# Pacing of the GpSimd row gathers in the third layer with filler memsets between bursts

A Trainium2 kernel in raw Bass, reviewed for correctness before it was run.

## The reference

~~~python
import numpy as np
import jax
import jax.numpy as jnp
def _softmax(x, axis=-1):
    return jax.nn.softmax(x, axis=axis)
def _gelu(x):
    return jax.nn.gelu(x, approximate=True)
def _silu(x):
    return jax.nn.silu(x)
def _sigmoid(x):
    return jax.nn.sigmoid(x)
def _layernorm(x, axis=-1, eps=1e-5):
    m = jnp.mean(x, axis=axis, keepdims=True)
    v = jnp.var(x, axis=axis, keepdims=True)
    return (x - m) / jnp.sqrt(v + eps)
def _scatter_add(tgt, idx, src, axis=0):
    return tgt.at[idx].add(src)
def _segment_sum(src, seg, n):
    return jax.ops.segment_sum(src, seg, n)
kernel_name = 'mk_adj_preln_d4_adj_128_d39bb3'
def setup_inputs(seed: int = 0):
    np.random.seed(seed)
    _w = jnp.asarray
    def _rec_inputs():
        import jax
        import jax.numpy as jnp
        _gk = jax.random.key(seed)
        x = -0.000929 + 1 * jax.random.normal(jax.random.fold_in(_gk, 1), (8192, 128), jnp.float32)
        _a = jax.random.bernoulli(jax.random.fold_in(_gk, 2), 0.000976562, (8192, 8192))
        _a = jnp.logical_or(_a, jnp.eye(8192, dtype=bool))
        _af = _a.astype(jnp.float32)
        _af = _af * jax.random.uniform(jax.random.fold_in(_gk, 3), (8192, 8192), jnp.float32, 0.05, 1)
        adj = _af
        return x, adj
    x, adj = _rec_inputs()
    def _L0_gnn_setup():
        import jax, jax.numpy as jnp
        import numpy as np
        N = 8192
        H = 128
        key = jax.random.key(seed)
        k_x, k_A, k_W = jax.random.split(key, 3)
        x = jax.random.normal(k_x, (N, H), dtype=jnp.float32)
        A = jax.random.uniform(k_A, (N, N), dtype=jnp.float32)
        alpha = jnp.array([0.5], dtype=jnp.float32)
        bound = 1.0 / np.sqrt(H)
        W = jax.random.uniform(k_W, (H, H), dtype=jnp.float32, minval=-bound, maxval=bound)
        b = jnp.zeros((H,), dtype=jnp.float32)
        t = jnp.zeros((1,), dtype=jnp.float32)
        return {'t': t, 'x': x, 'A': A, 'alpha': alpha, 'W': W, 'b': b}
    _L0_gnn_all = _L0_gnn_setup()
    _L0_gnn_in = {k: v for k, v in _L0_gnn_all.items() if k in ('t', 'alpha', 'W', 'b', )}
    del _L0_gnn_all
    def _L1_gnn_setup():
        import jax, jax.numpy as jnp
        import numpy as np
        EPS = 1e-05
        MIN_NORM = 1e-15
        def _norm(x):
            return jnp.maximum(jnp.linalg.norm(x, axis=-1, keepdims=True), MIN_NORM)
        def _artanh(x):
            return jnp.arctanh(jnp.clip(x, -1.0 + EPS, 1.0 - EPS))
        def expmap0(u):
            un = _norm(u)
            return jnp.tanh(un) * u / un
        def logmap0(y):
            yn = _norm(y)
            return _artanh(yn) * y / yn
        def mobius_matvec(W, x):
            mx = x @ W
            xn = _norm(x)
            mxn = _norm(mx)
            res = jnp.tanh(mxn / xn * _artanh(xn)) * mx / mxn
            zero = jnp.all(mx == 0.0, axis=-1, keepdims=True)
            return jnp.where(zero, 0.0, res)
        def mobius_scalar_mul(r, x):
            xn = _norm(x)
            return jnp.tanh(r * _artanh(xn)) * x / xn
        def _clamp_abs(x, eps=1e-10):
            return jnp.where(x >= 0.0, jnp.maximum(x, eps), jnp.minimum(x, -eps))
        key = jax.random.key(seed)
        k1, k2, k3 = jax.random.split(key, 3)
        N, D_IN, D_OUT = (8192, 128, 128)
        AVG_DEG = 64.0
        v = 0.1 * jax.random.normal(k1, (N, D_IN), dtype=jnp.float32)
        X = expmap0(v)
        mask = (jax.random.uniform(k2, (N, N)) < AVG_DEG / N).astype(jnp.float32)
        mask = mask + jnp.eye(N, dtype=jnp.float32)
        A_hat = mask / mask.sum(-1, keepdims=True)
        W = jax.random.uniform(k3, (D_IN, D_OUT), dtype=jnp.float32)
        return {'X': X, 'A_hat': A_hat, 'W': W}
    _L1_gnn_all = _L1_gnn_setup()
    _L1_gnn_in = {k: v for k, v in _L1_gnn_all.items() if k in ('W', )}
    del _L1_gnn_all
    def _L2_gnn_setup():
        import jax, jax.numpy as jnp
        import numpy as np
        N = 16384
        IN_F = 128
        OUT_F = 128
        TOP_K = 32
        key = jax.random.key(seed)
        kx, ka, kw, kb = jax.random.split(key, 4)
        x = jax.random.normal(kx, (N, IN_F), dtype=jnp.float32)
        adj = jax.random.uniform(ka, (N, N), dtype=jnp.float32)
        W = jax.random.normal(kw, (OUT_F, IN_F), dtype=jnp.float32) * (1.0 / np.sqrt(IN_F))
        b = jax.random.normal(kb, (OUT_F,), dtype=jnp.float32) * 0.01
        return {'x': x, 'adj': adj, 'W': W, 'b': b, 'top_k': TOP_K}
    _L2_gnn_all = _L2_gnn_setup()
    _L2_gnn_in = {k: v for k, v in _L2_gnn_all.items() if k in ('W', 'b', )}
    del _L2_gnn_all
    def _L3_gnn_setup():
        import jax, jax.numpy as jnp
        import numpy as np
        N = 8192
        DIN = 128
        DOUT = 128
        EPS = 1e-07
        GAMMA_MAX = 10000000.0
        def _mobius_scalar_mul(r, x):
            n = jnp.linalg.norm(x, axis=-1, keepdims=True)
            n_safe = jnp.clip(n, EPS, 1.0 - EPS)
            return jnp.tanh(r * jnp.arctanh(n_safe)) * x / n_safe
        def _logmap0(x):
            n = jnp.linalg.norm(x, axis=-1, keepdims=True)
            n_safe = jnp.clip(n, EPS, 1.0 - EPS)
            return jnp.arctanh(n_safe) * x / n_safe
        def _expmap0(v):
            n = jnp.linalg.norm(v, axis=-1, keepdims=True)
            n_safe = jnp.maximum(n, EPS)
            return jnp.tanh(n_safe) * v / n_safe
        key = jax.random.key(seed)
        k1, k2, k3, k4 = jax.random.split(key, 4)
        x = 0.01 * jax.random.normal(k1, (N, DIN), dtype=jnp.float32)
        adj = (jax.random.uniform(k2, (N, N)) < 0.004).astype(jnp.float32)
        W = 0.05 * jax.random.normal(k3, (DIN, DOUT), dtype=jnp.float32)
        b = 0.05 * jax.random.normal(k4, (DOUT,), dtype=jnp.float32)
        return {'x': x, 'adj': adj, 'W': W, 'b': b}
    _L3_gnn_all = _L3_gnn_setup()
    _L3_gnn_in = {k: v for k, v in _L3_gnn_all.items() if k in ('W', 'b', )}
    del _L3_gnn_all
    return {
        "x": x,
        "adj": adj,
        "L0_gnn_t": _L0_gnn_in["t"],
        "L0_gnn_alpha": _L0_gnn_in["alpha"],
        "L0_gnn_W": _L0_gnn_in["W"],
        "L0_gnn_b": _L0_gnn_in["b"],
        "L1_gnn_W": _L1_gnn_in["W"],
        "L2_gnn_W": _L2_gnn_in["W"],
        "L2_gnn_b": _L2_gnn_in["b"],
        "L3_gnn_W": _L3_gnn_in["W"],
        "L3_gnn_b": _L3_gnn_in["b"],
    }
def reference(x, adj, L0_gnn_t, L0_gnn_alpha, L0_gnn_W, L0_gnn_b, L1_gnn_W, L2_gnn_W, L2_gnn_b, L3_gnn_W, L3_gnn_b):
    import jax
    import jax.numpy as jnp
    def _L0_gnn_ref(t, x, A, alpha, W, b):
        import jax, jax.numpy as jnp
        import numpy as np
        N = 8192
        H = 128
        a = alpha[0]
        A_prime = a * A
        diag = jnp.diagonal(A_prime) + (1.0 - a)
        A_prime = A_prime.at[jnp.arange(N), jnp.arange(N)].set(diag)
        out_degree = A_prime.sum(axis=1)
        inv_deg = jnp.where(out_degree == 0.0, 0.0, 1.0 / out_degree)
        x = inv_deg[:, None] * A_prime @ x
        x = x @ W.T + b
        return jax.nn.relu(x)
    def _L1_gnn_ref(X, A_hat, W):
        import jax, jax.numpy as jnp
        import numpy as np
        EPS = 1e-05
        MIN_NORM = 1e-15
        def _norm(x):
            return jnp.maximum(jnp.linalg.norm(x, axis=-1, keepdims=True), MIN_NORM)
        def _artanh(x):
            return jnp.arctanh(jnp.clip(x, -1.0 + EPS, 1.0 - EPS))
        def expmap0(u):
            un = _norm(u)
            return jnp.tanh(un) * u / un
        def logmap0(y):
            yn = _norm(y)
            return _artanh(yn) * y / yn
        def mobius_matvec(W, x):
            mx = x @ W
            xn = _norm(x)
            mxn = _norm(mx)
            res = jnp.tanh(mxn / xn * _artanh(xn)) * mx / mxn
            zero = jnp.all(mx == 0.0, axis=-1, keepdims=True)
            return jnp.where(zero, 0.0, res)
        def mobius_scalar_mul(r, x):
            xn = _norm(x)
            return jnp.tanh(r * _artanh(xn)) * x / xn
        def _clamp_abs(x, eps=1e-10):
            return jnp.where(x >= 0.0, jnp.maximum(x, eps), jnp.minimum(x, -eps))
        XW = mobius_matvec(W, X)
        sq = jnp.sum(XW * XW, axis=-1, keepdims=True)
        gamma = 2.0 / jnp.maximum(1.0 - sq, EPS)
        nominator = A_hat @ (gamma * XW)
        denominator = _clamp_abs(A_hat @ (gamma - 1.0))
        two_mean = nominator / denominator
        m = mobius_scalar_mul(0.5, two_mean)
        r = A_hat.sum(-1, keepdims=True)
        AXW = mobius_scalar_mul(r, m)
        return expmap0(jax.nn.relu(logmap0(AXW)))
    def _L2_gnn_ref(x, adj, W, b, top_k):
        import jax, jax.numpy as jnp
        import numpy as np
        N = 16384
        IN_F = 128
        OUT_F = 128
        TOP_K = 32
        h = jnp.einsum('ni,oi->no', x, W) + b
        _, topk_idx = jax.lax.top_k(adj, top_k)
        h_agg = jnp.max(h[topk_idx], axis=1)
        return h_agg
    def _L3_gnn_ref(x, adj, W, b):
        import jax, jax.numpy as jnp
        import numpy as np
        N = 8192
        DIN = 128
        DOUT = 128
        EPS = 1e-07
        GAMMA_MAX = 10000000.0
        def _mobius_scalar_mul(r, x):
            n = jnp.linalg.norm(x, axis=-1, keepdims=True)
            n_safe = jnp.clip(n, EPS, 1.0 - EPS)
            return jnp.tanh(r * jnp.arctanh(n_safe)) * x / n_safe
        def _logmap0(x):
            n = jnp.linalg.norm(x, axis=-1, keepdims=True)
            n_safe = jnp.clip(n, EPS, 1.0 - EPS)
            return jnp.arctanh(n_safe) * x / n_safe
        def _expmap0(v):
            n = jnp.linalg.norm(v, axis=-1, keepdims=True)
            n_safe = jnp.maximum(n, EPS)
            return jnp.tanh(n_safe) * v / n_safe
        n = adj.shape[0]
        a = jnp.eye(n, dtype=adj.dtype) + adj
        D = 1.0 / jnp.sqrt(jnp.sum(a, axis=1))
        a = a * D[:, None] * D[None, :]
        r2 = jnp.sum(x * x, axis=-1, keepdims=True)
        gamma = jnp.minimum(2.0 / (1.0 - r2), GAMMA_MAX)
        num = a * gamma
        den = jnp.sum(a * (gamma - 1.0), axis=-1, keepdims=True)
        coef = num / den
        aggr = coef @ x
        aggr = _mobius_scalar_mul(0.5, aggr)
        u = _logmap0(aggr)
        y = jax.nn.relu(u @ W + b)
        return _expmap0(y)
    h = jnp.maximum(_layernorm(x, axis=-1), 0.0)
    x = x + _L0_gnn_ref(L0_gnn_t, h, adj, L0_gnn_alpha, L0_gnn_W, L0_gnn_b)
    h = jnp.maximum(_layernorm(x, axis=-1), 0.0)
    x = x + _L1_gnn_ref(h, adj, L1_gnn_W)
    h = jnp.maximum(_layernorm(x, axis=-1), 0.0)
    x = x + _L2_gnn_ref(h, adj, L2_gnn_W, L2_gnn_b, 32)
    h = jnp.maximum(_layernorm(x, axis=-1), 0.0)
    x = x + _L3_gnn_ref(h, adj, L3_gnn_W, L3_gnn_b)
    return x
_drawn_inputs = setup_inputs
def setup_inputs(seed=0):
    import zlib
    import numpy as np
    out = dict(_drawn_inputs(seed))
    spreads = {'L0_gnn_b': (0.0, 0.1)}
    factors = {'L1_gnn_W': 64.0, 'L2_gnn_b': 8.0, 'L3_gnn_W': 57.505, 'L3_gnn_b': 3.605}
    for name, (base, spread) in spreads.items():
        noise = np.random.default_rng([zlib.crc32(name.encode()), seed]).standard_normal(out[name].shape)
        drawn = base * np.exp(spread * noise) if base else spread * noise
        out[name] = jnp.asarray(drawn.astype(out[name].dtype))
    for name, factor in factors.items():
        out[name] = (out[name] * factor).astype(out[name].dtype)
    return out
~~~

## The kernel before

This version passed the check below.

Parts that the change does not touch are left out, as marked.

~~~python
import concourse.bass as bass
from concourse import mybir
from contextlib import ExitStack
P = 128
TPG = 4
GROUP = TPG * P
PIECE = 512
SLOTS = 4
TOPK = 32
PREFIX = 64
NEAR = 4
ROUNDS_ALL = TOPK // 8
NEAR_OWN, NEAR_POOL = 3, 12
FAR_OWN, FAR_POOL = 6, 22
NEAR_CUTS = [5, 6, 8, NEAR_POOL]
FAR_CUTS = [12, 14, 17, FAR_POOL]
STRIDE = 8320
NAT = 4
CT = 4
SGG = 2
LN_EPS = 1e-5
fp32 = mybir.dt.float32
u32 = mybir.dt.uint32
u16 = mybir.dt.uint16
i32 = mybir.dt.int32
ALU = mybir.AluOpType
ACT = mybir.ActivationFunctionType
AX = mybir.AxisListType
RMAX = bass.bass_isa.ReduceOp.max
FAR_BELOW = -3.0e38
NOT_HERE = -3.0e37
class Steps:
    def __init__(self, engine, semaphore, carrier):
        self.engine, self.semaphore, self.carrier = engine, semaphore, carrier
        self.base, self.turn, self.per, self.k = 0, None, 0, 0
    def value(self, k):
        return self.base + k if self.turn is None else self.turn * self.per + (self.base + k)
    def mark(self, instruction):
        instruction.then_inc(self.semaphore, 1)
        self.k += 1
        return self.k
    def settle(self, k=None, tell=None):
        self.engine.wait_ge(self.semaphore, self.value(self.k if k is None else k))
        if tell is not None:
            self.engine.sem_inc(tell, 1)
        elif self.turn is not None:
            self.engine.sem_inc(self.carrier, 1)
    def link(self, instruction, tell=None):
        self.mark(instruction)
        self.settle(tell=tell)
    def enter(self, turn, per):
        self.base, self.turn, self.per, self.k = self.base + self.k, turn, per, 0
    def leave(self, turns):
        assert self.k == self.per, (self.k, self.per)
        self.base, self.turn, self.k = self.base + turns * self.per, None, 0
def build(nc, x, adj, alpha, w0, b0, w1, w2, b2, w3, b3, out):
    N = x.shape[0]
    NT = N // P
    NG = NT // TPG
    NPC = N // PIECE
    BPP = PIECE // P
    NP = NT // 2
    K4 = NPC // SLOTS
    NSG = NG // SGG
    TSG = TPG * SGG
    SGW = GROUP * SGG
    CHUNKS = NT // CT
    ROW = P + 1
    SPANS = [(0, 3), (3, 6), (6, 8)]
    NEAR_GROUPS = [[], [0], [1, 2, 3], [4, 5, 6], [7, 8, 9], [10, 11, 12], [13, 14, 15], []]
    PREPS = [(0, 3), (3, 6), (6, 9), (9, 12), (12, 16)]
    UNIT_GAP = 12
    PAIRS = NG * NP
    NPIECES = NG * NPC
    NKEY = 3
    KROWS = 2
    GBG = 8
    assert NPC % SLOTS == 0 and CT == BPP == TPG and NSG == 8 and NEAR * PIECE == 2 * SGW
    assert N + PREFIX <= STRIDE and TPG * STRIDE < 65536
    x_v = x.rearrange("(t p) f -> p t f", p=P)
    out_v = out.rearrange("(t p) f -> p t f", p=P)
    adj_v = adj.rearrange("(g r p) (c x) -> g c p r x", p=P, r=TPG, x=PIECE)
    adj_rows = adj.rearrange("(t p) n -> t p n", p=P)
    HEAD = PREFIX + 1
    table = nc.dram_tensor("h_table", (HEAD + N, P), fp32).ap()
    near_table = table[0:HEAD + NEAR * PIECE, :]
    table_v = table[HEAD:HEAD + N, :].rearrange("(t p) f -> p t f", p=P)
    turned = nc.dram_tensor("adj_turned", (NG, NP, P, 2 * GROUP), fp32).ap()
    turned_v = turned.rearrange("(s h) k p (b x) -> s k p b h x", h=SGG, b=2)
    ctx = ExitStack()
    with ctx:
        def sb(name, shape, dt=fp32):
            return ctx.enter_context(nc.sbuf_tensor(name, shape, dt))
        def pb(name, shape):
            return ctx.enter_context(nc.psum_tensor(name, shape, fp32))
        def sem(name):
            return ctx.enter_context(nc.semaphore(name))
        X = sb("X", [P, NT, P])
        HB = sb("HB", [P, NT, ROW])
        H = HB[:, :, 0:P]
        GR = sb("GR", [P, NT, ROW])
        G = GR[:, :, 0:P]
        AGG = H
        D = sb("D", [P, 9 * 1024])
        PIECES = sb("PIECES", [P, max(SLOTS * TPG * PIECE, N)])
        ATS = sb("ATS", [P, NAT, 2 * GROUP])
        AT = [ATS[:, i, :] for i in range(NAT)]
        HT = sb("HT", [P, 2, GROUP])
        agg4 = sb("agg4", [P, TPG, P])
        wnat = agg4[:, 0:2, :]
        iota = sb("iota", [P, PIECE])
        e4 = sb("e4", [P, 2, TPG])
        junk_rows = sb("junk_rows", [P, P])
        ident = sb("ident", [P, P])
        W = [sb(f"W{i}", [P, P]) for i in range(4)]
        bias = sb("bias", [P, 3, P])
        alph = sb("alph", [P, 2])
        IDXN = sb("IDXN", [P, NT, 1 + NEAR_OWN], u16)
        IDXF = sb("IDXF", [P, NT, FAR_OWN], u16)
        POOLN = sb("POOLN", [P, NG, NEAR_POOL], u16)
        POOLF = sb("POOLF", [P, NG, FAR_POOL], u16)
        idx_own = [sb(f"idx_own{i}", [P, TPG * FAR_OWN], u32) for i in range(2)]
        idx_pool = [sb(f"idx_pool{i}", [P, FAR_POOL], u32) for i in range(2)]
        aside = [0]
        def later(n):
            aside[0] += n
            assert aside[0] <= PIECE
            return iota[:, aside[0] - n:aside[0]]
        keep = [later(TPG * FAR_POOL).rearrange("p (r k) -> p r k", r=TPG) for _ in range(2)]
        over = later(5 * FAR_POOL).rearrange("p (a k) -> p a k", a=5)
        fidx_row = later(TOPK)
        OWNM = sb("OWNM", [P, NT])
        own4 = sb("own4", [P, TPG])
        RS = sb("RS", [P, NT])
        DEN = sb("DEN", [P, NT])
        FLAGS = sb("FLAGS", [P, 3, NG])
        CTL = sb("CTL", [1, 4, NT], i32)
        sm = sb("sm", [P, 14, NT])
        DINV = sb("DINV", [P, NT])
        R2 = sb("R2", [P, NT])
        RSP = sb("RSP", [P, NT])
        EPSR = sb("EPSR", [P, NT])
        s4 = sb("s4", [P, 14, TPG])
        f8 = sb("f8", [P, 8])
        fidx = sb("fidx", [P, TOPK], u32)
        pfxn = sb("pfxn", [HEAD, P])
        nothing = sb("nothing", [P, FAR_OWN])
        no_key = sb("no_key", [P, FAR_POOL])
        IDXG = sb("IDXG", [P, NT, TOPK], u16)
        idx_extra = sb("idx_extra", [P, TOPK], u32)
        tsc = sb("tsc", [P, 2, 6])
        eps_col = sb("eps_col", [P, 1])
        pieces = [PIECES[:, i * TPG * PIECE:(i + 1) * TPG * PIECE].rearrange("p (r x) -> p r x", r=TPG)
                  for i in range(SLOTS)]
        slot_v = [PIECES[:, i * 2 * SGW:(i + 1) * 2 * SGW].rearrange("p (b h x) -> p b h x", b=2, h=SGG)
                  for i in range(SLOTS)]
        wide = [PIECES[:, i * 2 * SGW:(i + 1) * 2 * SGW].rearrange("p (b x) -> p b x", b=2) for i in range(SLOTS)]
        SQ = D[:, 0:N].rearrange("p (t f) -> p t f", f=P)
        def slots(first, count):
            return D[:, first * P:(first + count) * P].rearrange("p (k f) -> p k f", f=P)
        OWN_N, OWN_F = TPG * (1 + NEAR_OWN), TPG * FAR_OWN
        near_own = [slots(i * OWN_N, OWN_N) for i in range(2)]
        near_pool = [slots(2 * OWN_N + i * NEAR_POOL, NEAR_POOL) for i in range(2)]
        near_kept = slots(2 * (OWN_N + NEAR_POOL), NEAR_POOL)
        far_own = [slots(i * OWN_F, OWN_F) for i in range(2)]
        far_pool = slots(2 * OWN_F, FAR_POOL)
        extra = slots(0, TOPK)
        pfx = D[:, 71 * P:72 * P].rearrange("p (k f) -> p k f", f=PREFIX)
        FLAGR = D[:, N:N + 3 * NG].rearrange("p (a t) -> p a t", t=NG)
        ctlf = D[0:1, N + 3 * NG:N + 7 * NG].rearrange("p (a t) -> p a t", t=NG)
        flat = ATS[:, :, :].rearrange("p i x -> p (i x)")
        GB = flat.rearrange("p (g r f) -> p g r f", r=TPG, f=P)
        Hc = [flat[:, i * CT * ROW:(i + 1) * CT * ROW].rearrange("p (t f) -> p t f", f=ROW) for i in range(2)]
        far_kept = flat[:, 2 * CT * ROW:2 * CT * ROW + FAR_POOL * P].rearrange("p (k f) -> p k f", f=P)
        gmax, pmax = agg4[:, 0, :], agg4[:, 1, :]
        xc = agg4[:, 2:4, :]
        CW = NPC * 8
        at = [0]
        def part(n):
            at[0] += n
            assert at[0] <= D.shape[1]
            return D[:, at[0] - n:at[0]]
        cand = [part(TPG * CW).rearrange("p (c r e) -> p c r e", r=TPG, e=8) for _ in range(2)]
        cbase = part(TPG * NPC)
        pos = part(TPG * CW).rearrange("p (c r e) -> p c r e", r=TPG, e=8)
        keys = part(TPG * CW).rearrange("p (c r e) -> p c r e", r=TPG, e=8)
        zero = part(TPG * PREFIX).rearrange("p (r k) -> p r k", r=TPG)
        zcum = part(TPG * PREFIX).rearrange("p (r k) -> p r k", r=TPG)
        ones = part(PREFIX)
        top = part(TPG * 16).rearrange("p (r k) -> p r k", r=TPG)
        topd = part(TPG * 16).rearrange("p (r k) -> p r k", r=TPG)
        taken = part(TPG * 16).rearrange("p (r k) -> p r k", r=TPG)
        pooln = part(16)
        poolf = part(24)
        row_base = part(TPG)
        KEY = [part(TPG * PIECE).rearrange("p (r x) -> p r x", r=TPG) for _ in range(NKEY)]
        psT = [pb(f"psT{i}", [P, 2 * GROUP]) for i in range(2)]
        psU = pb("psU", [P, 2 * GROUP])
        psA, psN = psU[:, 0:GROUP], psU[:, GROUP:2 * GROUP]
        psX = pb("psX", [P, GROUP])
        psY = pb("psY", [P, GROUP])
        halves = [psN, psA]
        scratch = [0]
        def narrow(n):
            scratch[0] += n
            assert scratch[0] <= psY.shape[1]
            return psY[:, scratch[0] - n:scratch[0]]
        s4p = narrow(14 * TPG).rearrange("p (k r) -> p k r", r=TPG)
        e4p = narrow(2 * TPG).rearrange("p (k r) -> p k r", r=TPG)
        basep = narrow(TPG * NPC)
        ownp = narrow(TPG)
        smp = narrow(14 * 12).rearrange("p (k t) -> p k t", t=12)
        def sum4(r):
            return (psA, psN)[r // 2][:, (r % 2) * ROW:(r % 2 + 1) * ROW]
        def sum4_rows(h):
            return (psA, psN)[h][:, 0:2 * ROW].rearrange("p (r f) -> p r f", f=ROW)
        junk_tile = junk_rows[:, :]
        banks = [[psT[i][:, 0:GROUP], psT[i][:, GROUP:2 * GROUP], (psA, psN)[i]] for i in range(2)]
        def acc(i, r):
            return banks[i][r // 3][:, (r % 3) * ROW:(r % 3 + 1) * ROW]
        def acc_rows(i, n):
            count = SPANS[n][1] - SPANS[n][0]
            return banks[i][n][:, 0:count * ROW].rearrange("p (r f) -> p r f", f=ROW)
        def opens(r):
            return any(r == first for first, _ in SPANS)
        def closes(r):
            return any(r == end - 1 for _, end in SPANS)
        s_load = sem("s_load")
        s_ident = sem("s_ident")
        ident_ready = sem("ident_ready")
        pick_constants = sem("pick_constants")
        prefix_copied = sem("prefix_copied")
        weights_transposed = sem("weights_transposed")
        carrier = {e: sem(f"carrier_{e}") for e in ("dve", "act", "pe", "sp", "pool")}
        dve_step = sem("dve_step")
        pick_step = sem("pick_step")
        act_step = sem("act_step")
        piece_loaded = [sem(f"piece_loaded{i}") for i in range(SLOTS)]
        pass_ready = sem("pass_ready")
        pair_transposed = sem("pair_transposed")
        pair_copied = sem("pair_copied")
        pair_used = sem("pair_used")
        masked = sem("masked")
        keyed = sem("keyed")
        scanned = sem("scanned")
        agg_copied = sem("agg_copied")
        x_updated = sem("x_updated")
        h1_ready = sem("h1_ready")
        g_ready = sem("g_ready")
        flags_ready = sem("flags_ready")
        flags_reduced = sem("flags_reduced")
        ctl_ready = sem("ctl_ready")
        row_loaded = sem("row_loaded")
        row_used = sem("row_used")
        general_step = sem("general_step")
        for_act = sem("for_act")
        from_act = sem("from_act")
        staged = sem("staged")
        stage_read = sem("stage_read")
        hT_copied = sem("hT_copied")
        projected = sem("projected")
        proj_out = sem("proj_out")
        pair_stored = [sem(f"pair_stored{i}") for i in range(NAT)]
        piece_multiplied = sem("piece_multiplied")
        sg_copied = sem("sg_copied")
        squared = sem("squared")
        sums_squared = sem("sums_squared")
        h2_ready = sem("h2_ready")
        pj_turned = sem("pj_turned")
        pj_copied = sem("pj_copied")
        pj_out = sem("pj_out")
        pj_taken = sem("pj_taken")
        prefix_t = sem("prefix_t")
        prefix_scanned = sem("prefix_scanned")
        prefix_n = sem("prefix_n")
        prefix_ready = sem("prefix_ready")
        head_stored = sem("head_stored")
        table_stored = [sem(f"table_stored{s}") for s in range(NSG)]
        idx_staged = sem("idx_staged")
        near_gathered = [sem(f"near_gathered{i}") for i in range(2)]
        far_own_gathered = [sem(f"far_own_gathered{i}") for i in range(2)]
        far_pool_gathered = sem("far_pool_gathered")
        far_pool_free = sem("far_pool_free")
        pool_kept = sem("pool_kept")
        pool_reduced = sem("pool_reduced")
        merged = sem("merged")
        extra_constants = sem("extra_constants")
        extra_staged = sem("extra_staged")
        extra_gathered = [sem(f"extra_gathered{i}") for i in range(2)]
        extra_reduced = sem("extra_reduced")
        x_ready = sem("x_ready")
        rooted = sem("rooted")
        scaled = sem("scaled")
        tiles_made = sem("tiles_made")
        sums_added = sem("sums_added")
        out_scaled = sem("out_scaled")
        out_taken = sem("out_taken")
        x_done = sem("x_done")
        s_out = sem("s_out")
        block = ctx.enter_context(nc.Block())
        LOADS = 9 * 16
        HALF = [slice(0, NT // 2), slice(NT // 2, NT)]
        UNITS = NG
        STORED = 16 * (PAIRS // NAT)
        def pause(count):
            for _ in range(count):
                yield
        FULL_N = 16 * (OWN_N + NEAR_POOL)
        PIECES_L1 = NSG * NP
        def prep_rows(first, end):
            return sm[:, :, 0:(end - first) * TPG] if end == NG else smp[:, :, 0:(end - first) * TPG]
        def tiles_of(A, g):
            return A[:, bass.ds(g * TPG, TPG)]
        def loaded(q):
            return 16 * (NG * K4 + q // SLOTS + 1)
        @block.sync
        def _(sp):
            sp.dma_start(X[:, :, :], x_v).then_inc(s_load, 16)
            sp.dma_start(wnat[:, 0, :], w0).then_inc(s_load, 16)
            sp.dma_start(wnat[:, 1, :], w2).then_inc(s_load, 16)
            sp.dma_start(W[1][:, :], w1).then_inc(s_load, 16)
            sp.dma_start(W[3][:, :], w3).then_inc(s_load, 16)
            for n, b in enumerate((b0, b2, b3)):
                sp.dma_start(bias[:, n, :], b.partition_broadcast(P)).then_inc(s_load, 16)
            sp.dma_start(alph[:, 0:1], alpha.partition_broadcast(P)).then_inc(s_load, 16)
            def general_rows():
                sp.wait_ge(ctl_ready, 1)
                any_general = sp.value_load(CTL[0:1, 3, 0:1], min_val=0, max_val=1)
                with sp.If(any_general > 0):
                    with sp.Fori(0, NT) as t:
                        general = sp.value_load(CTL[0:1, 2, bass.ds(t, 1)], min_val=0, max_val=1)
                        sp.wait_ge(row_used, t + 1)
                        sp.sem_inc(carrier["sp"], 1)
                        with sp.If(general > 0):
                            sp.dma_start(D[:, 0:N], adj_rows[bass.ds(t, 1), :, :]).then_inc(row_loaded, 16)
                        with sp.Else():
                            sp.dma_start(D[0:16, 0:8], adj_rows[0, 0:16, 0:8]).then_inc(row_loaded, 16)
            def store_pairs(n):
                for K in (2 * n, 2 * n + 1):
                    sp.wait_ge(pair_copied, K + 1)
                    sp.dma_start(turned[K // NP, K % NP, :, :], AT[K % NAT]).then_inc(pair_stored[K % NAT], 16)
            for n in range(NPIECES):
                if n >= SLOTS:
                    store_pairs(n - SLOTS)
                    sp.wait_ge(pair_transposed, 2 * (n - SLOTS + 1))
                    sp.wait_ge(masked, 2 * (n - SLOTS + 1))
                    if (n - SLOTS) % NPC == 0:
                        sp.wait_ge(scanned, 2 * (n - SLOTS) + 1)
                sp.dma_start(pieces[n % SLOTS], adj_v[n // NPC, n % NPC, :, :, :]).then_inc(piece_loaded[n % SLOTS], 16)
            for n in range(NPIECES - SLOTS, NPIECES):
                store_pairs(n)
            def load_wide(q, s, k):
                sp.wait_ge(piece_multiplied, q + 1)
                sp.dma_start(slot_v[q % SLOTS], turned_v[s, k, :, :, :, :]).then_inc(piece_loaded[q % SLOTS], 16)
            sp.wait_ge(pair_transposed, PAIRS)
            sp.wait_ge(masked, 2 * NPIECES)
            for s in range(NSG):
                for i in range(NAT):
                    sp.wait_ge(pair_stored[i], STORED * (s + 1) // NSG)
                for k in range(NP):
                    load_wide(s * NP + k, s, k)
                if s == 0:
                    general_rows()
            for c in range(CHUNKS):
                for s in range(NSG):
                    for kk in range(2):
                        n = (c * NSG + s) * 2 + kk
                        load_wide(PIECES_L1 + n, s, 2 * c + kk)
            for k in range(2):
                sp.wait_ge(x_done, k + 1)
                sp.dma_start(out_v[:, HALF[k], :], X[:, HALF[k], :]).then_inc(s_out, 16)
            sp.wait_ge(s_out, 32)
        @block.gpsimd
        def _(pool):
            pool.memset(ident[:, :], 0.0).then_inc(s_ident, 1)
            pool.wait_ge(s_ident, 1)
            pool.affine_select(out=ident[:, :], in_=ident[:, :], compare_op=ALU.not_equal, fill=1.0,
                               base=0, pattern=[[-1, P]], channel_multiplier=1).then_inc(ident_ready, 1)
            pool.iota(own4[:, :], [[P + STRIDE, TPG]], base=1, channel_multiplier=1,
                      allow_small_or_imprecise_dtypes=True).then_inc(ident_ready, 1)
            pool.iota(iota[:, :], [[1, PIECE]], base=1, channel_multiplier=0,
                      allow_small_or_imprecise_dtypes=True).then_inc(ident_ready, 1)
            pool.memset(nothing[:, :], float(PREFIX)).then_inc(extra_constants, 1)
            pool.memset(IDXG[:, :, :], PREFIX).then_inc(extra_constants, 1)
            pool.memset(no_key[:, :], 0.0).then_inc(extra_constants, 1)
            pool.wait_ge(extra_constants, 3)
            pool.memset(pfxn[PREFIX:HEAD, :], FAR_BELOW).then_inc(extra_constants, 1)
            pool.wait_ge(pass_ready, 1)
            pool.memset(ones, 1.0).then_inc(pick_constants, 1)
            pool.memset(taken, -7.0).then_inc(pick_constants, 1)
            pool.iota(row_base, [[STRIDE, TPG]], base=-PREFIX, channel_multiplier=0,
                      allow_small_or_imprecise_dtypes=True).then_inc(pick_constants, 1)
            pool.iota(cbase, [[PIECE, NPC], [STRIDE, TPG]], base=0, channel_multiplier=0,
                      allow_small_or_imprecise_dtypes=True).then_inc(pick_constants, 1)
            for n in range(NPIECES):
                for r in range(TPG):
                    key = KEY[n % NKEY][:, r, :]
                    if r % KROWS == 0:
                        pool.wait_ge(masked, 2 * n + r // KROWS + 1)
                    pool.tensor_tensor(key, key, iota[:, :], ALU.mult).then_inc(keyed, 1)
            pool.wait_ge(flags_ready, 1)
            pool.partition_all_reduce(FLAGR[:, :, :].rearrange("p a t -> p (a t)"),
                                      FLAGS[:, :, :].rearrange("p a t -> p (a t)"), P, RMAX)\
                .then_inc(flags_reduced, 1)
            def gather(slot, rows, index, done, inc):
                pool.indirect_dma_start(slot, None, rows, bass.IndirectOffsetOnAxis(ap=index, axis=0)).then_inc(done, inc)
            def pool_gathers(ring, rows, index, n, cuts, done):
                def leaf(count):
                    most = ring.shape[1]
                    for k in range(count):
                        share = most * (k + 1) // count - most * k // count
                        gather(ring[:, k, :], rows, index[:, k:k + 1], done, 16 * share)
                if len(cuts) == 1:
                    leaf(cuts[0])
                    return
                with pool.If(n < cuts[0] + 1):
                    leaf(cuts[0])
                with pool.Else():
                    pool_gathers(ring, rows, index, n, cuts[1:], done)
            pool.wait_ge(ctl_ready, 1)
            for s in range(SGG):
                pool.wait_ge(table_stored[s], 16)
            pool.wait_ge(head_stored, 16)
            with pool.Fori(0, NG // 2) as i:
                for par in range(2):
                    n = pool.value_load(CTL[0:1, 0, bass.ds(i * 2 + par, 1)], min_val=1, max_val=NEAR_POOL)
                    pool.wait_ge(idx_staged, i * 2 + (par + 1))
                    pool.sem_inc(carrier["pool"], 1)
                    for k in range(OWN_N):
                        gather(near_own[par][:, k, :], near_table, idx_own[par][:, k:k + 1], near_gathered[par], 16)
                    pool_gathers(near_pool[par], near_table, idx_pool[par], n, NEAR_CUTS, near_gathered[par])
            for s in range(SGG, NSG):
                pool.wait_ge(table_stored[s], 16)
            any_general = pool.value_load(CTL[0:1, 3, 0:1], min_val=0, max_val=1)
            with pool.If(any_general > 0):
                with pool.Fori(0, NT) as t:
                    pool.wait_ge(extra_staged, t + 1)
                    pool.sem_inc(carrier["pool"], 1)
                    for k in range(TOPK):
                        gather(extra[:, k, :], table, idx_extra[:, k:k + 1], extra_gathered[k % 2], 16)
                    for i in range(2):
                        pool.wait_ge(extra_gathered[i], t * (8 * TOPK) + 8 * TOPK)
                        pool.sem_inc(carrier["pool"], 1)
                pool.wait_ge(extra_reduced, NT)
            with pool.Fori(0, NG // 2) as i:
                for par in range(2):
                    n = pool.value_load(CTL[0:1, 1, bass.ds(i * 2 + par, 1)], min_val=1, max_val=FAR_POOL)
                    pool.wait_ge(idx_staged, i * 2 + (NG + par + 1))
                    pool.sem_inc(carrier["pool"], 1)
                    for k in range(OWN_F):
                        gather(far_own[par][:, k, :], table, idx_own[par][:, k:k + 1], far_own_gathered[par], 16)
                    pool.wait_ge(far_pool_free, i * 2 + (par + 1))
                    pool.sem_inc(carrier["pool"], 1)
                    pool_gathers(far_pool, table, idx_pool[par], n, FAR_CUTS, far_pool_gathered)
        @block.tensor
        def _(pe):
            pe.wait_ge(s_load, LOADS)
            pe.wait_ge(ident_ready, 3)
            nc.tensor.transpose(psX[:, 0:P], wnat[:, 0, :], ident[:, :])
            nc.tensor.transpose(psX[:, P:2 * P], wnat[:, 1, :], ident[:, :]).then_inc(weights_transposed, 1)
            def project(n, w):
                with pe.Fori(0, NG // 2) as i:
                    for h in range(2):
                        pe.wait_ge(staged, i * 2 + (n * NG + h + 1))
                        for r in range(TPG):
                            last = nc.tensor.transpose(psT[h][:, r * P:(r + 1) * P],
                                                       AT[h][:, r * P:(r + 1) * P], ident[:, :])
                        last.then_inc(stage_read, 1)
                    for h, ps in enumerate((psX, psY)):
                        pe.wait_ge(hT_copied, i * 2 + (n * NG + h + 1))
                        pe.wait_ge(proj_out, i * 2 + (n * NG + h + 1))
                        for r in range(TPG):
                            last = nc.tensor.matmul(ps[:, r * P:(r + 1) * P],
                                                    AT[h][:, GROUP + r * P:GROUP + (r + 1) * P], W[w][:, :],
                                                    start=True, stop=True)
                        last.then_inc(projected, 1)
            def turn_pair(K):
                n, h = K // 2, K % 2
                if h == 0:
                    pe.wait_ge(piece_loaded[n % SLOTS], 16 * (n // SLOTS + 1))
                if K >= 2:
                    pe.wait_ge(pair_copied, K - 1)
                for b in range(2):
                    x0 = h * 2 * P + b * P
                    for r in range(TPG):
                        last = nc.tensor.transpose(psT[h][:, b * GROUP + r * P:b * GROUP + (r + 1) * P],
                                                   pieces[n % SLOTS][:, r, x0:x0 + P], ident[:, :])
                last.then_inc(pair_transposed, 1)
            def add_pair(K):
                g, k = K // NP, K % NP
                pe.wait_ge(pair_copied, K + 1)
                if g and k == 0:
                    pe.wait_ge(agg_copied, g)
                for b in range(2):
                    j = 2 * k + b
                    for r in range(TPG):
                        last = nc.tensor.matmul(sum4(r), AT[K % NAT][:, b * GROUP + r * P:b * GROUP + (r + 1) * P],
                                                HB[:, j, :], start=(j == 0 and r % 2 == 0),
                                                stop=(j == NT - 1 and r % 2 == 1))
                last.then_inc(pair_used, 1)
            def turn_h1(u, b):
                pe.wait_ge(h1_ready, b + 1)
                if u and b < len(PREPS) - 1:
                    pe.wait_ge(pj_taken, u)
                elif u:
                    pe.wait_ge(pj_copied, u)
                for r in range(TPG):
                    last = nc.tensor.transpose(psX[:, r * P:(r + 1) * P], G[:, u * TPG + r, :], ident[:, :])
                last.then_inc(pj_turned, 1)
            def project_h1(u, b):
                pe.wait_ge(pj_copied, u + 1)
                if u:
                    pe.wait_ge(pj_taken, u)
                for r in range(TPG):
# ... lines 515 to 641 left out
        def _(act):
# ... lines 643 to 664 left out
            def mask(K):
                n, rows = K // 2, slice(K % 2 * KROWS, (K % 2 + 1) * KROWS)
                act.wait_ge(piece_loaded[n % SLOTS], 16 * (n // SLOTS + 1))
                if n >= NKEY:
                    act.wait_ge(scanned, K - 2 * NKEY + 1)
                nc.scalar.activation(KEY[n % NKEY][:, rows, :], pieces[n % SLOTS][:, rows, :], ACT.Sign)\
                    .then_inc(masked, 1)
            def copy_sums(g):
# ... lines 673 to 757 left out
            def l1_rows(s):
# ... lines 759 to 792 left out
                if first == 0:
# ... lines 794 to 798 left out
                    act.wait_ge(extra_constants, 4)
                    nc.scalar.dma_start(table[0:HEAD, :], pfxn[:, :]).then_inc(head_stored, 16)
            def l3_tile(t):
                c, par = t // CT, t % 2
# ... lines 803 to 873 left out
        def _(dve):
# ... lines 875 to 953 left out
            def pick(g):
# ... lines 955 to 991 left out
                pk.mark(v.tensor_scalar(pf, kf, 0.0, None, ALU.is_gt))
                for part_of, to, _ in parts:
                    for r in range(TPG):
                        pk.mark(v.max(top[:, r, to:to + 8], keys[:, part_of, r, :]))
                    pk.settle()
                    yield
                for part_of, to, count in parts:
                    pk.mark(v.tensor_copy(taken[:, :, to:to + count], top[:, :, to:to + count]))
                pk.settle()
                for part_of, to, _ in parts:
                    for r in range(TPG):
                        pk.mark(v.match_replace(keys[:, part_of, r, :], taken[:, r, to:to + 8], keys[:, part_of, r, :], 0.0))
                    pk.settle()
                    yield
# ... lines 1006 to 1070 left out
            def prepare(first, end):
                ts = slice(first * TPG, end * TPG)
                n = (end - first) * TPG
                rows = prep_rows(first, end)
                def T(k):
                    return rows[:, k, :]
                def U(k):
                    return sm[:, k, ts]
# ... lines 1079 to 1102 left out
                y, ys, q, y2, m = T(5), U(1), T(11), U(10), U(9)
                link(v.tensor_scalar(rows[:, 2:4, :], sm[:, 7:9, ts], 1e-15, None, ALU.max))
                mark(v.tensor_scalar(ys, T(2), 1.0 - 1e-5, None, ALU.min))
                link(v.tensor_scalar(y, T(2), 1.0 - 1e-5, None, ALU.min))
# ... lines 1107 to 1180 left out
            def general_form():
                STEPS = 3 * ROUNDS_ALL + 7
# ... lines 1183 to 1211 left out
            def stage_list(q):
# ... lines 1213 to 1217 left out
                own, pooled = (IDXN[:, ts, :], POOLN[:, g, :]) if q < NG else (IDXF[:, ts, :], POOLF[:, g, :])
                held = OWN_N if q < NG else OWN_F
                key, o1, o2, o3, at_row = [over[:, k, 0:count] for k in range(5)]
                mark(v.tensor_copy(idx_own[par][:, 0:held], own.rearrange("p t k -> p (t k)")))
                link(v.tensor_copy(key, pooled))
                for k, o in enumerate((o1, o2, o3)):
# ... lines 1224 to 1227 left out
                link(v.scalar_tensor_tensor(at_row, o3, -float(STRIDE), at_row, ALU.mult, ALU.add))
                mark(v.tensor_scalar(idx_pool[par][:, 0:count], at_row, float(PREFIX), None, ALU.add))
                mark(v.tensor_scalar(keep[par][:, 0, 0:count], o1, NOT_HERE, None, ALU.mult))
                mark(v.tensor_scalar(keep[par][:, 3, 0:count], o3, -NOT_HERE, NOT_HERE, ALU.mult, ALU.add))
# ... lines 1232 to 1235 left out
                settle(tell=idx_staged)
            def pool_max(out, ring, kept, mask, n, cuts, done):
                def leaf(count):
                    if done:
                        dve.wait_ge(pool_reduced, done)
                    v.tensor_tensor(kept[:, 0:count, :], ring[:, 0:count, :],
                                    mask[:, 0:count].unsqueeze(2).to_broadcast([P, count, P]), ALU.add).then_inc(pool_kept, 1)
                    dve.wait_ge(pool_kept, done + 1)
                    v.tensor_reduce(out, kept[:, 0:count, :].rearrange("p k f -> p f k"), AX.X, ALU.max)\
                        .then_inc(pool_reduced, 1)
                if len(cuts) == 1:
                    leaf(cuts[0])
                    return
                with dve.If(n < cuts[0] + 1):
                    leaf(cuts[0])
                with dve.Else():
                    pool_max(out, ring, kept, mask, n, cuts[1:], done)
            def near_group(g):
                par, base = g % 2, GB[:, g % GBG, :, :]
                n = dve.value_load(CTL[0:1, 0, g:g + 1], min_val=1, max_val=NEAR_POOL)
                dve.wait_ge(near_gathered[par], FULL_N * (g // 2 + 1))
                if g == 0:
                    for i in range(NAT):
# ... lines 1259 to 1263 left out
                for r in range(TPG):
                    pool_max(agg4[:, r, :], near_pool[par], near_kept, keep[par][:, r, :], n, NEAR_CUTS, g * TPG + r)
                dve.wait_ge(pool_reduced, (g + 1) * TPG)
                settle()
# ... lines 1268 to 1294 left out
            def far_tile(t):
# ... lines 1296 to 1300 left out
                if r == 0:
                    dve.wait_ge(far_own_gathered[par], 16 * OWN_F * (g // 2 + 1))
                dve.sem_inc(carrier["dve"], 1)
                link(v.tensor_reduce(gmax, far_own[par][:, r * FAR_OWN:(r + 1) * FAR_OWN, :].rearrange("p k f -> p f k"),
                                     AX.X, ALU.max))
                link(v.tensor_tensor(gmax, gmax, AGG[:, t, :], ALU.max))
                if r == 0:
                    dve.wait_ge(far_pool_gathered, 16 * FAR_POOL * (g + 1))
                    dve.sem_inc(carrier["dve"], 1)
                pool_max(pmax, far_pool, far_kept, keep[par][:, r, :], n, FAR_CUTS, NT + t)
                dve.wait_ge(pool_reduced, NT + t + 1)
                dve.sem_inc(carrier["dve"], 1)
# ... lines 1313 to 1513 left out
_INS = ["x", "adj", "L0_gnn_alpha", "L0_gnn_W", "L0_gnn_b", "L1_gnn_W", "L2_gnn_W", "L2_gnn_b", "L3_gnn_W",
        "L3_gnn_b"]
def kernel(**inputs):
# ... lines 1517 to 1521 left out
    for name in _INS:
        a = np.ascontiguousarray(inputs[name])
        arrays[f"in_{name}"] = a
        args.append(nc.dram_tensor(f"in_{name}", a.shape, mybir.dt.from_np(a.dtype), kind="ExternalInput").ap())
    out = nc.dram_tensor("out_x", inputs["x"].shape, mybir.dt.float32, kind="ExternalOutput").ap()
# ... lines 1527 to 1530 left out
~~~

## The change

The change spaces out the indirect row gathers that GpSimd issues for the near and far passes. Before every fifth gather the engine runs four short byte-wide memsets into two 128-column slots of `D` that the gather rings leave free. The gathers then go out in bursts of `BURST`, leaving gaps for other DMA traffic. No gathered data, completion count or consumer is meant to change.

~~~diff
--- before.py
+++ after.py
@@ -14,15 +14,17 @@
 FAR_OWN, FAR_POOL = 6, 22
 NEAR_CUTS = [5, 6, 8, NEAR_POOL]
 FAR_CUTS = [12, 14, 17, FAR_POOL]
 STRIDE = 8320
+BURST = 5
 NAT = 4
 CT = 4
 SGG = 2
 LN_EPS = 1e-5
 fp32 = mybir.dt.float32
 u32 = mybir.dt.uint32
 u16 = mybir.dt.uint16
+u8 = mybir.dt.uint8
 i32 = mybir.dt.int32
 ALU = mybir.AluOpType
 ACT = mybir.ActivationFunctionType
 AX = mybir.AxisListType
@@ -164,8 +166,9 @@
         near_kept = slots(2 * (OWN_N + NEAR_POOL), NEAR_POOL)
         far_own = [slots(i * OWN_F, OWN_F) for i in range(2)]
         far_pool = slots(2 * OWN_F, FAR_POOL)
         extra = slots(0, TOPK)
+        idle = [D[:, k * P:(k + 1) * P].bitcast(u8) for k in (70, 71)] * 2
         pfx = D[:, 71 * P:72 * P].rearrange("p (k f) -> p k f", f=PREFIX)
         FLAGR = D[:, N:N + 3 * NG].rearrange("p (a t) -> p a t", t=NG)
         ctlf = D[0:1, N + 3 * NG:N + 7 * NG].rearrange("p (a t) -> p a t", t=NG)
         flat = ATS[:, :, :].rearrange("p i x -> p (i x)")
@@ -283,8 +286,9 @@
         far_pool_free = sem("far_pool_free")
         pool_kept = sem("pool_kept")
         pool_reduced = sem("pool_reduced")
         merged = sem("merged")
+        rested = sem("rested")
         extra_constants = sem("extra_constants")
         extra_staged = sem("extra_staged")
         extra_gathered = [sem(f"extra_gathered{i}") for i in range(2)]
         extra_reduced = sem("extra_reduced")
@@ -403,21 +407,26 @@
                                       FLAGS[:, :, :].rearrange("p a t -> p (a t)"), P, RMAX)\
                 .then_inc(flags_reduced, 1)
             def gather(slot, rows, index, done, inc):
                 pool.indirect_dma_start(slot, None, rows, bass.IndirectOffsetOnAxis(ap=index, axis=0)).then_inc(done, inc)
-            def pool_gathers(ring, rows, index, n, cuts, done):
+            def rest():
+                for part_of in idle:
+                    pool.memset(part_of, 0).then_inc(rested, 1)
+            def pool_gathers(ring, rows, index, n, cuts, done, held):
                 def leaf(count):
                     most = ring.shape[1]
                     for k in range(count):
+                        if (held + k) % BURST == 0:
+                            rest()
                         share = most * (k + 1) // count - most * k // count
                         gather(ring[:, k, :], rows, index[:, k:k + 1], done, 16 * share)
                 if len(cuts) == 1:
                     leaf(cuts[0])
                     return
                 with pool.If(n < cuts[0] + 1):
                     leaf(cuts[0])
                 with pool.Else():
-                    pool_gathers(ring, rows, index, n, cuts[1:], done)
+                    pool_gathers(ring, rows, index, n, cuts[1:], done, held)
             pool.wait_ge(ctl_ready, 1)
             for s in range(SGG):
                 pool.wait_ge(table_stored[s], 16)
             pool.wait_ge(head_stored, 16)
@@ -426,10 +435,13 @@
                     n = pool.value_load(CTL[0:1, 0, bass.ds(i * 2 + par, 1)], min_val=1, max_val=NEAR_POOL)
                     pool.wait_ge(idx_staged, i * 2 + (par + 1))
                     pool.sem_inc(carrier["pool"], 1)
                     for k in range(OWN_N):
+                        if k % BURST == 0:
+                            rest()
                         gather(near_own[par][:, k, :], near_table, idx_own[par][:, k:k + 1], near_gathered[par], 16)
-                    pool_gathers(near_pool[par], near_table, idx_pool[par], n, NEAR_CUTS, near_gathered[par])
+                    pool_gathers(near_pool[par], near_table, idx_pool[par], n, NEAR_CUTS, near_gathered[par],
+                                 OWN_N)
             for s in range(SGG, NSG):
                 pool.wait_ge(table_stored[s], 16)
             any_general = pool.value_load(CTL[0:1, 3, 0:1], min_val=0, max_val=1)
             with pool.If(any_general > 0):
@@ -447,12 +459,14 @@
                     n = pool.value_load(CTL[0:1, 1, bass.ds(i * 2 + par, 1)], min_val=1, max_val=FAR_POOL)
                     pool.wait_ge(idx_staged, i * 2 + (NG + par + 1))
                     pool.sem_inc(carrier["pool"], 1)
                     for k in range(OWN_F):
+                        if k % BURST == 0:
+                            rest()
                         gather(far_own[par][:, k, :], table, idx_own[par][:, k:k + 1], far_own_gathered[par], 16)
                     pool.wait_ge(far_pool_free, i * 2 + (par + 1))
                     pool.sem_inc(carrier["pool"], 1)
-                    pool_gathers(far_pool, table, idx_pool[par], n, FAR_CUTS, far_pool_gathered)
+                    pool_gathers(far_pool, table, idx_pool[par], n, FAR_CUTS, far_pool_gathered, OWN_F)
         @block.tensor
         def _(pe):
             pe.wait_ge(s_load, LOADS)
             pe.wait_ge(ident_ready, 3)
~~~

## The check

The check is the build for the chip, then a run in the instruction-level simulator with its race detector on. The run must end, and the outputs must be finite and agree with the reference within bounds. The ways it can end:

A. it passes
B. a data race: two accesses to the same memory (SBUF, PSUM or DRAM) that nothing orders, a PSUM bank conflict among them
C. a semaphore race: a wait that different increments can meet, or an increment or clear that is not ordered with a wait and can change what the wait sees
D. deadlock or hang: instructions wait on each other for ever, whether the build finds the cycle, the simulator stops, or the run times out
E. NaN or inf turns up in an output or on the way
F. wrong values: finite, but they differ from the reference by more than the check allows
G. a read of memory that was never written or still holds another tile's data, or an access out of bounds
H. the build refuses the kernel: no space, an operand or instruction that the hardware rules do not allow, or a check of the builder such as low-precision accumulation
I. the chip stops the program with an error

## The review, before the run

The only new memory accesses are writes to `idle`, which is `D[:, 70*P:72*P]`, columns 8960 to 9215. The questions are who else uses those columns and what orders them against GpSimd.

**Ring layout.** `OWN_N` is 16 and `OWN_F` is 24.
- The near buffers take slots 0–31 (`near_own`), 32–55 (`near_pool`) and 56–67 (`near_kept`).
- The far buffers take 0–47 (`far_own`) and 48–69 (`far_pool`).
- `extra` takes 0–31. `SQ` and the general row loads stop at column 8192, which is slot 63.
- `FLAGR` and `ctlf` end at 8304.

Slots 70 and 71 are outside all of these. `D` has 9216 columns, so slot 71 is in bounds.

**Layer 0 scratch.** Summing the `part()` calls gives 2924 columns before `KEY`, and `KEY[2]` covers 7020–9067. Its row 3 (8556–9067) overlaps slot 70. The users are ACT masks, GpSimd multiplies and DVE scans. GpSimd passes `pool.wait_ge(flags_ready, 1)` and `ctl_ready` before the first `rest()`. The existing `FLAGR` write already lands in row 2 of the same `KEY[2]` behind `flags_ready` alone, and that version passed.

**Prefix scratch.** `pfx` is exactly slot 71. It is consumed on the way to `pfxn`, which ACT sends with `.then_inc(head_stored, 16)`. GpSimd waits `pool.wait_ge(head_stored, 16)` before both gather loops. The semaphore names show a chain of scan, transpose and copy, though its middle is in omitted lines. Both loops are later than the last use of `pfx`.

**Counts that consumers wait for.** The `gather` calls and their `share` increments are unchanged.
- Near still delivers 16·(16+12) = 448 per group, which is `FULL_N`.
- Far pool still delivers 16·22 per group in every branch.
- Both callers of `pool_gathers` pass the new `held`, and the recursion forwards it.

**The new semaphore.** `rested` rises by four per rest.
- Near: k = 0, 5, 10, 15, then pool k = 4, 9, so at most 6 rests.
- Far: k = 0, 5, 10, 15, 20, then pool k = 1, 6, 11, 16, 21, so at most 10 rests.
- Over 16 groups that is at most 384 + 640 = 1024 increments.

The count differs between branches, but nothing waits on `rested`. No wait can be met by the wrong increment and none can starve. Existing semaphores reach higher values: `far_pool_gathered` reaches 5632.

**Deadlock.** The memsets wait on nothing. GpSimd only issues its gathers later, and the waits on `idx_staged` and `far_pool_free` keep their values.

**Operands.** The bitcast turns 128 fp32 columns into 512 bytes per partition, and a byte operand may start anywhere in SBUF. The value is integer 0. The file shows no other `bitcast` that changes element size, so a small build risk stays.

**Values.** Nothing reads `idle` during or after the gather loops, so the outputs cannot change.

**Least trusted place.** `idle` is `(70, 71) * 2`, so one rest writes slot 70, then 71, then 70, then 71. Later rests and later trips write them again, with no wait on `rested` anywhere. If the detector wanted a semaphore between two writes of one engine, the first and third memsets would already be a race.

The case for safety is that both writes come from GpSimd over the same partitions. The Trainium skill (GPSIMD Engine Reference) says each core serves the same 16 partitions of every instruction and takes instructions in order. Its hazard is a read of partitions that a different core wrote, and no read exists here. PE also accumulates repeatedly into the same PSUM columns without waits, so repeated writes by one engine are not always refused, though PE may be a special case. Against this, `pool_max` waits on `pool_reduced` before rewriting `kept` on DVE, which may show a stricter detector or only caution. This doubt is not fully closed.

A 0.66, B 0.21, C 0.02, D 0.02, E 0.01, F 0.01, G 0.01, H 0.05, I 0.01.

Forecast: A.

## The result

The version failed with a data race.

~~~text
RaceCondition: Single-core race (core 0)
WRITE(D) without proper synchronization with prior op WRITE(D) which is Pool instruction #1044, but this WRITE is only synchronized with Pool instructions through #1043.
Prior Instruction I-4559 :  PL Memset out=[dt.uint8@D_set+35840:[[36864, 128], [1, 512]]] mode=Const constant=0  update:S[rested]++1
Current Instruction I-4561 :  PL Memset out=[dt.uint8@D_set+35840:[[36864, 128], [1, 512]]] mode=Const constant=0  update:S[rested]++1
~~~

## The repair

A later version passed the same check. Against the failing version:

~~~diff
--- before.py
+++ after.py
@@ -161,19 +161,19 @@
         def slots(first, count):
             return D[:, first * P:(first + count) * P].rearrange("p (k f) -> p k f", f=P)
         OWN_N, OWN_F = TPG * (1 + NEAR_OWN), TPG * FAR_OWN
         near_own = [slots(i * OWN_N, OWN_N) for i in range(2)]
         near_pool = [slots(2 * OWN_N + i * NEAR_POOL, NEAR_POOL) for i in range(2)]
         near_kept = slots(2 * (OWN_N + NEAR_POOL), NEAR_POOL)
         far_own = [slots(i * OWN_F, OWN_F) for i in range(2)]
         far_pool = slots(2 * OWN_F, FAR_POOL)
         extra = slots(0, TOPK)
-        idle = [D[:, k * P:(k + 1) * P].bitcast(u8) for k in (70, 71)] * 2
+        idle = [D[:, k * P:(k + 1) * P].bitcast(u8) for k in (70, 71)]
         pfx = D[:, 71 * P:72 * P].rearrange("p (k f) -> p k f", f=PREFIX)
         FLAGR = D[:, N:N + 3 * NG].rearrange("p (a t) -> p a t", t=NG)
         ctlf = D[0:1, N + 3 * NG:N + 7 * NG].rearrange("p (a t) -> p a t", t=NG)
         flat = ATS[:, :, :].rearrange("p i x -> p (i x)")
         GB = flat.rearrange("p (g r f) -> p g r f", r=TPG, f=P)
         Hc = [flat[:, i * CT * ROW:(i + 1) * CT * ROW].rearrange("p (t f) -> p t f", f=ROW) for i in range(2)]
         far_kept = flat[:, 2 * CT * ROW:2 * CT * ROW + FAR_POOL * P].rearrange("p (k f) -> p k f", f=P)
         gmax, pmax = agg4[:, 0, :], agg4[:, 1, :]
         xc = agg4[:, 2:4, :]
@@ -402,76 +402,85 @@
                     if r % KROWS == 0:
                         pool.wait_ge(masked, 2 * n + r // KROWS + 1)
                     pool.tensor_tensor(key, key, iota[:, :], ALU.mult).then_inc(keyed, 1)
             pool.wait_ge(flags_ready, 1)
             pool.partition_all_reduce(FLAGR[:, :, :].rearrange("p a t -> p (a t)"),
                                       FLAGS[:, :, :].rearrange("p a t -> p (a t)"), P, RMAX)\
                 .then_inc(flags_reduced, 1)
             def gather(slot, rows, index, done, inc):
                 pool.indirect_dma_start(slot, None, rows, bass.IndirectOffsetOnAxis(ap=index, axis=0)).then_inc(done, inc)
-            def rest():
-                for part_of in idle:
-                    pool.memset(part_of, 0).then_inc(rested, 1)
-            def pool_gathers(ring, rows, index, n, cuts, done, held):
+            def rests(first, last):
+                return len([k for k in range(first, last) if k % BURST == 0])
+            def rest(so_far, held):
+                pool.wait_ge(rested, so_far + (2 * rests(0, held) + 2))
+                pool.sem_inc(carrier["pool"], 1)
+                for area in idle:
+                    pool.memset(area, 0).then_inc(rested, 1)
+            def own_gathers(ring, rows, index, done, so_far):
+                for k in range(ring.shape[1]):
+                    if k % BURST == 0:
+                        rest(so_far, k)
+                    gather(ring[:, k, :], rows, index[:, k:k + 1], done, 16)
+            def pool_gathers(ring, rows, index, n, cuts, done, so_far, held):
                 def leaf(count):
                     most = ring.shape[1]
                     for k in range(count):
                         if (held + k) % BURST == 0:
-                            rest()
+                            rest(so_far, held + k)
                         share = most * (k + 1) // count - most * k // count
                         gather(ring[:, k, :], rows, index[:, k:k + 1], done, 16 * share)
+                    if rests(held + count, held + most):
+                        pool.sem_inc(rested, 2 * rests(held + count, held + most))
                 if len(cuts) == 1:
                     leaf(cuts[0])
                     return
                 with pool.If(n < cuts[0] + 1):
                     leaf(cuts[0])
                 with pool.Else():
-                    pool_gathers(ring, rows, index, n, cuts[1:], done, held)
+                    pool_gathers(ring, rows, index, n, cuts[1:], done, so_far, held)
+            RESTS_N, RESTS_F = rests(0, OWN_N + NEAR_POOL), rests(0, OWN_F + FAR_POOL)
+            pool.sem_inc(rested, 2)
             pool.wait_ge(ctl_ready, 1)
             for s in range(SGG):
                 pool.wait_ge(table_stored[s], 16)
             pool.wait_ge(head_stored, 16)
             with pool.Fori(0, NG // 2) as i:
                 for par in range(2):
                     n = pool.value_load(CTL[0:1, 0, bass.ds(i * 2 + par, 1)], min_val=1, max_val=NEAR_POOL)
                     pool.wait_ge(idx_staged, i * 2 + (par + 1))
                     pool.sem_inc(carrier["pool"], 1)
-                    for k in range(OWN_N):
-                        if k % BURST == 0:
-                            rest()
-                        gather(near_own[par][:, k, :], near_table, idx_own[par][:, k:k + 1], near_gathered[par], 16)
+                    so_far = i * (4 * RESTS_N) + 2 * par * RESTS_N
+                    own_gathers(near_own[par], near_table, idx_own[par], near_gathered[par], so_far)
                     pool_gathers(near_pool[par], near_table, idx_pool[par], n, NEAR_CUTS, near_gathered[par],
-                                 OWN_N)
+                                 so_far, OWN_N)
             for s in range(SGG, NSG):
                 pool.wait_ge(table_stored[s], 16)
             any_general = pool.value_load(CTL[0:1, 3, 0:1], min_val=0, max_val=1)
             with pool.If(any_general > 0):
                 with pool.Fori(0, NT) as t:
                     pool.wait_ge(extra_staged, t + 1)
                     pool.sem_inc(carrier["pool"], 1)
                     for k in range(TOPK):
                         gather(extra[:, k, :], table, idx_extra[:, k:k + 1], extra_gathered[k % 2], 16)
                     for i in range(2):
                         pool.wait_ge(extra_gathered[i], t * (8 * TOPK) + 8 * TOPK)
                         pool.sem_inc(carrier["pool"], 1)
                 pool.wait_ge(extra_reduced, NT)
             with pool.Fori(0, NG // 2) as i:
                 for par in range(2):
                     n = pool.value_load(CTL[0:1, 1, bass.ds(i * 2 + par, 1)], min_val=1, max_val=FAR_POOL)
                     pool.wait_ge(idx_staged, i * 2 + (NG + par + 1))
                     pool.sem_inc(carrier["pool"], 1)
-                    for k in range(OWN_F):
-                        if k % BURST == 0:
-                            rest()
-                        gather(far_own[par][:, k, :], table, idx_own[par][:, k:k + 1], far_own_gathered[par], 16)
+                    so_far = i * (4 * RESTS_F) + (2 * par * RESTS_F + 2 * NG * RESTS_N)
+                    own_gathers(far_own[par], table, idx_own[par], far_own_gathered[par], so_far)
                     pool.wait_ge(far_pool_free, i * 2 + (par + 1))
                     pool.sem_inc(carrier["pool"], 1)
-                    pool_gathers(far_pool, table, idx_pool[par], n, FAR_CUTS, far_pool_gathered, OWN_F)
+                    pool_gathers(far_pool, table, idx_pool[par], n, FAR_CUTS, far_pool_gathered, so_far, OWN_F)
         @block.tensor
         def _(pe):
             pe.wait_ge(s_load, LOADS)
             pe.wait_ge(ident_ready, 3)
             nc.tensor.transpose(psX[:, 0:P], wnat[:, 0, :], ident[:, :])
             nc.tensor.transpose(psX[:, P:2 * P], wnat[:, 1, :], ident[:, :]).then_inc(weights_transposed, 1)
             def project(n, w):
                 with pe.Fori(0, NG // 2) as i:
                     for h in range(2):
~~~

## Which parts matter

Each of these was run through the same check:

- only the part of the repair at lines 170 to 170 (from `idle = [D[:, k * P:(k + 1) * P].bitcast(u8) for k in (70, 71)] * 2`) of the failing version: failed with a data race, as before
- the repair without its part at lines 170 to 170 (from `idle = [D[:, k * P:(k + 1) * P].bitcast(u8) for k in (70, 71)] * 2`) of the failing version: failed with a data race, as before

## Why

**The fault.** `idle = [D[:, k * P:(k + 1) * P].bitcast(u8) for k in (70, 71)] * 2` is a list of four areas in which slots 70 and 71 each appear twice. `rest()` walks that list with `pool.memset(part_of, 0).then_inc(rested, 1)`. Each memset raises `rested`, but no line of the program waits on `rested`. One rest therefore writes slot 70, 71, 70, 71 with no wait between the first and third writes.

The tool message matches this. Both memsets write `D_set+35840`, and 70 · 128 · 4 = 35840 bytes, which is slot 70. The row pitch of 36864 is 9216 fp32 columns, and the length of 512 is one slot in bytes. The instruction names I-4559 and I-4561 are two apart, as the first and third memsets of one `rest()` are. Memsets of the same slot in different rests are further apart, because slot 71 and gathers stand between them. The second write is ordered only through Pool instruction #1043, while the first write is #1044. The detector does not take the Pool engine's program order as ordering between these two writes.

A second unordered pair lies behind the first. The next rest writes slots 70 and 71 again after a burst of gathers, still with no wait on `rested`.

**What removes it.** Two parts are needed, and the runs of parts decide this.
- Dropping `* 2` leaves one write per slot in each rest. Alone it still failed with a data race. By the code, what remains is the pair across two rests; that run's message is not shown.
- `pool.wait_ge(rested, so_far + (2 * rests(0, held) + 2))` orders each rest after all earlier ones. Without the dropped `* 2` it still failed with a data race. Each rest would then still write slot 70 twice, and would raise `rested` by four where the wait formula allows for two.

The counts come out exactly. `RESTS_N` is 6 (positions 0 to 25) and `RESTS_F` is 10 (0 to 45). The first rest waits for 2, supplied by `pool.sem_inc(rested, 2)`. The next waits for 4, which needs both memsets of the first. A short branch makes up for the rests it skips: a near leaf of 5, 6 or 8 adds 2, a far leaf of 12 or 14 adds 4, and a far leaf of 17 adds 2. So `rested` rises by 12 per near group and 20 per far group, whichever branch runs. `so_far` uses the same figures, with 2 · 16 · 6 = 192 before the far loop. Each wait needs every earlier increment, so this is real ordering and not mere silence.

**Lines that carry no ordering.** `own_gathers` gathers two loops into one function and hands `so_far` on to `rest`, and `area` is a new name for `part_of`.

**Not settled.** No run separates `pool.sem_inc(carrier["pool"], 1)` or the initial offset of 2 from the wait. The report does not say which rest was reached first. Nothing shows whether the added waits keep the intended pacing.

## On a chip

No harm on a chip is shown: every one of these memsets writes the same constant 0, and nothing in the printed code reads slots 70 and 71 once the gather loops have begun, so either order leaves the same bytes. The Trainium skill's page "GPSIMD Engine Reference" also says that a Q7 core keeps its own 16 partitions and starts the next instruction after finishing its share; no run on a chip is shown.

## The review in hindsight

The review named the right pair, slot 70 written by "the first and third memsets" with no wait, and then chose A with B at 0.21.

The step that went wrong is "The case for safety is that both writes come from GpSimd over the same partitions." That argues about the engine's cores, whereas letter B asks whether anything orders two accesses in the race detector's eyes. The forecast leaned on issue order on one engine counting there, a point the review raised and left open. The comparison with PE accumulation did not carry over either, as the review itself half allowed.

The code held evidence the other way. On this same engine, `pool.wait_ge(s_ident, 1)` stands between the memset of `ident` and the `affine_select` that reads and rewrites it. On DVE, `dve.wait_ge(pool_reduced, done)` stands before `kept` is written again, a line the review itself cited.

The review also observed that "nothing waits on `rested`" and used it there to clear the semaphore letter; it came back to the missing wait under "Least trusted place". The same observation says that no wait on `rested` covers the completion of these memsets.

## What to carry to other kernels

When filler or scratch writes are added to an engine other than PE, list every repeated write of the same bytes, within one call and from one call to the next, and find the semaphore wait or explicit drain between each two; the run above refused two memsets of one slot on one engine. A `then_inc` that nothing waits on orders nothing. When such a wait is added and the number of increments depends on a branch, make every branch raise the semaphore by the same total, as the repair does, and check that each wait needs every earlier increment, so that a make-up increment cannot stand in for a write that has not finished. An argument that the bytes come out the same on the chip does not answer a race detector.
